# A change to a kernel

A Trainium2 kernel in Tile for eight cores. Each change is traced through the code before it is run; then its result is given, and at the end why.

## The inputs

From the reference program:

~~~python
kernel_name = 'mk_conv_preact_d2_conv_nchw512_r2_0f2770'
~~~

The reference program's inputs, by name, type and shape, before any split over the cores:

~~~text
x: bfloat16 [2, 256, 32, 32]
L0_conv_norm_w: bfloat16 [256]
L0_conv_norm_b: bfloat16 [256]
L0_conv_in_proj_w: bfloat16 [1024, 256]
L0_conv_conv_w: bfloat16 [512, 1, 4]
L0_conv_conv_b: bfloat16 [512]
L0_conv_x_proj_w: bfloat16 [48, 512]
L0_conv_dt_proj_w: bfloat16 [512, 16]
L0_conv_dt_proj_b: bfloat16 [512]
L0_conv_A_log: bfloat16 [512, 16]
L0_conv_D: bfloat16 [512]
L0_conv_out_proj_w: bfloat16 [256, 512]
L1_conv_qkv_w: bfloat16 [768, 256]
L1_conv_dw_w: bfloat16 [768, 1, 5, 5]
L1_conv_pw_w: bfloat16 [96, 8, 8]
L1_conv_proj_w: bfloat16 [256, 512]
L1_conv_bn_gamma: bfloat16 [256]
L1_conv_bn_beta: bfloat16 [256]
L1_conv_bn_mean: bfloat16 [256]
L1_conv_bn_var: bfloat16 [256]
~~~

## The kernel

This version passes the check below.

~~~python
import numpy as np
import ml_dtypes
import concourse.bass as bass
from concourse import mybir
from concourse.libnrt import PhysicalAddress, logical_to_physical_core_id
from concourse.replica_groups import get_dma_mask_from_physical
F32 = mybir.dt.float32
BF16 = mybir.dt.bfloat16
ACT = mybir.ActivationFunctionType
ALU = mybir.AluOpType
GROUP = ("core_b", "hbm")
TOKENS = 1024
FRONT = 512
SCAN = [(0, 512), (512, 384), (896, 128)]
BLOCKS = 16
SKEW = 6
DECAY = 2
POOL_PAIRS = [{1, 3}, {0, 2, 4}, {0, 1, 2, 3, 4}]
ENGINES = {mybir.EngineType.PE, mybir.EngineType.DVE, mybir.EngineType.Activation, mybir.EngineType.Pool}
def input_shard_spec():
    return {
        "x": ("core_a", None, None, None),
        "L0_conv_conv_w": (GROUP, None, None),
        "L0_conv_conv_b": (GROUP,),
        "L0_conv_x_proj_w": (None, GROUP),
        "L0_conv_dt_proj_w": (GROUP, None),
        "L0_conv_dt_proj_b": (GROUP,),
        "L0_conv_A_log": (GROUP, None),
        "L0_conv_D": (GROUP,),
        "L1_conv_qkv_w": (GROUP, None),
        "L1_conv_dw_w": (GROUP, None, None, None),
        "L1_conv_pw_w": (GROUP, None, None),
    }
def _tables():
    p = np.arange(128)
    ident = np.eye(128)
    gather = (np.arange(248)[None, :] == p[:, None] // 16 + 120).astype(np.float64)
    bd8 = (p[:, None] // 8 == p[None, :] // 8).astype(np.float64)
    hm = (p[:, None] // 8 == np.arange(16)[None, :]).astype(np.float64)
    center = np.concatenate([ident - 1 / 256, np.full((128, 128), -1 / 256)], axis=1)
    fold = (p[:, None] % 64 == np.arange(64)[None, :]).astype(np.float64)
    early = np.concatenate([ident, center, gather, bd8, hm, fold], axis=1).astype(ml_dtypes.bfloat16)
    k = np.arange(96)
    head, part, chan = k // 24, (k % 24) // 8, k % 8
    q = np.arange(128)
    late = []
    for m in range(2):
        for c in range(2):
            want = np.where(q < 64, *[(1, 2), (2, 0)][m])
            match = (4 * c + head[:, None] == (q[None, :] % 64) // 8) & (part[:, None] == want[None, :])
            late += [match, match & (chan[:, None] == q[None, :] % 8)]
    place = (head[:, None] == np.arange(32)[None, :] // 8) & (chan[:, None] == np.arange(32)[None, :] % 8)
    late = np.concatenate(late + [place], axis=1).astype(ml_dtypes.bfloat16)
    gm = (bd8 / 8192).astype(np.float32)
    rep = np.zeros((8, 128, 128))
    for core in range(8):
        mine = (p // 64 == core // 4)[:, None]
        rep[core] = mine * (p[:, None] % 16 == p[None, :] % 16)
    return early, late, gm, rep.astype(ml_dtypes.bfloat16)
def kernel(tc, ins, outs):
    nc = tc.nc
    early_np, late_np, gm_np, rep_np = _tables()
    tabs = {k: nc.inline_tensor(v, name=k + "_tab") for k, v in [("early", early_np), ("late", late_np), ("gm", gm_np), ("rep", rep_np)]}
    with (
        tc.sbuf_pool(name="per", bufs=1) as per,
        tc.sbuf_pool(name="work", bufs=2) as work,
        tc.psum_pool(name="ps", bufs=2) as psum,
    ):
        dtr = [per.tile([128, FRONT], mybir.dt.float32r, name=f"dtr{k}") for k in range(2)]
        bcr = [per.tile([128, 2 * FRONT], BF16, name=f"bcr{k}") for k in range(2)]
        last = len(SCAN) - 1
        yr = [per.tile([128, 8, n if k == last else n // 8], BF16, name=f"yr{k}") for k, (_, n) in enumerate(SCAN)]
        xs = [per.tile([128, 8, 2, n // 8], BF16, name=f"xs{k}") for k, (_, n) in enumerate(SCAN[:last])]
        x2g = [per.tile([128, 8, 2, 2, n // 8], BF16, name=f"x2g{k}") for k, (_, n) in enumerate(SCAN[:last])]
        stg = [per.tile([128, 8, 8], F32, name=f"stg{k}") for k in range(last)]
        x2r = per.tile([128, 8, 2, 128], BF16, name="x2r")
        attr = per.tile([128, 8, 128], BF16, name="attr")
        finr = per.tile([128, 2, 2, TOKENS], BF16, name="finr")
        landing = dict(dtr=dtr, bcr=bcr, yr=yr, xs=xs, x2g=x2g, stg=stg, x2r=x2r, attr=attr, finr=finr)
        received = [t[:] for t in dtr + bcr + yr + xs + x2g + stg + [x2r, attr, finr]]
        with tc.collective(replica_groups=[list(range(8))], shared_outs=received, sems=3 * len(SCAN) + 8) as cc:
            sems = list(cc.sems)
            def exchange(*pairs, **pattern):
                sem = sems.pop()
                inc = sum(cc.remote_dma_broadcast_einops(dst, src, remote_sem=sem, **pattern) for dst, src in pairs)
                cc.wait_inc(sem, inc, acquire=[dst for dst, _ in pairs])
            def collect(pieces):
                slots = [sems.pop() for _ in pieces]
                for arm in tc.SwitchCoreId([mybir.EngineType.Pool]):
                    first = arm.logical - arm.logical % 8
                    phys = [logical_to_physical_core_id(first + r, arm.node_id_4) for r in range(8)]
                    masks = [get_dma_mask_from_physical(p, phys[0]) for p in phys]
                    root = PhysicalAddress.from_phys(phys[0], node_id=arm.node_id_4)
                    me = arm.logical % 8
                    for (src, land), sem in zip(pieces, slots):
                        cc.remote_dma(land[:, 128 * me : 128 * me + 128], src, remote_sem=sem, pid=root.pnc, routing_id=root.rid, dma_engine_mask=masks[me])
                    if me == 0:
                        for (_, land), sem in zip(pieces, slots):
                            cc.wait_inc(sem, sum(m.bit_count() for m in masks), acquire=[land])
            with tc.manual_schedule(engines=ENGINES):
                _body(tc, nc, ins, outs[0], tabs, per, work, psum, exchange, collect, **landing)
def _body(tc, nc, ins, out, tabs, per, work, psum, exchange, collect, dtr, bcr, yr, xs, x2g, stg, x2r, attr, finr):
    V, S, G, T = nc.vector, nc.scalar, nc.gpsimd, nc.tensor
    def bank(tag, dtype=F32):
        width = 512 if dtype == F32 else 1024
        return psum.tile([128, width], dtype, name="b" + tag, tag=tag, bufs=1 if tag in "yz" else 2)
    xall = per.tile([128, 2, TOKENS], BF16, name="xall")
    xt = [xall[:, c, :] for c in range(2)]
    xsrc = ins["x"][0].rearrange("c h w -> c (h w)")
    nc.sync.dma_start(out=xt[0], in_=xsrc[0:128, :])
    S.dma_start(out=xt[1], in_=xsrc[128:256, :])
    early = per.tile([128, tabs["early"].shape[1]], BF16, name="early")
    nc.sync.dma_start(out=early[:], in_=tabs["early"][:, :])
    cuts = np.cumsum([0, 128, 256, 248, 128, 16, 64])
    ident, center, gath, bd8, hm, fold = [early[:, a:b] for a, b in zip(cuts[:-1], cuts[1:])]
    rows_a = per.tile([7, 128], BF16, name="rows_a")
    for k, name in enumerate(["norm_w", "norm_b"]):
        G.dma_start(out=rows_a[2 * k : 2 * k + 2, :], in_=ins["L0_conv_" + name][:].rearrange("(c p) -> c p", p=128))
    for k, name in enumerate(["conv_b", "dt_proj_b", "D"]):
        G.dma_start(out=rows_a[4 + k : 5 + k, :], in_=ins["L0_conv_" + name][:].unsqueeze(0))
    cw = per.tile([128, 4], BF16, name="cw")
    G.dma_start(out=cw[:], in_=ins["L0_conv_conv_w"][:, 0, :])
    gm = per.tile([128, 128], F32, name="gm")
    nc.sync.dma_start(out=gm[:], in_=tabs["gm"][:, :])
    pid = nc.sync.partition_id()
    wi = per.tile([128, 2, 256], BF16, name="wi")
    wi_src = ins["L0_conv_in_proj_w"][:, :].rearrange("(s q p) c -> q p s c", s=2, q=4)
    nc.sync.dma_start(out=wi[:], in_=wi_src[bass.ds(pid % 4, 1)].rearrange("a p s c -> (a p) s c"))
    wx = per.tile([48, 128], BF16, name="wx")
    nc.sync.dma_start(out=wx[:], in_=ins["L0_conv_x_proj_w"][:, :])
    rep = per.tile([128, 128], BF16, name="rep")
    nc.sync.dma_start(out=rep[:], in_=tabs["rep"][bass.ds(pid, 1), :, :].rearrange("a p c -> (a p) c"))
    wdt = per.tile([128, 16], BF16, name="wdt")
    nc.sync.dma_start(out=wdt[:], in_=ins["L0_conv_dt_proj_w"][:, :])
    alog = per.tile([16, 128], BF16, name="alog")
    nc.sync.dma_start(out=alog[:], in_=ins["L0_conv_A_log"][:, :].rearrange("(k d) n -> k (d n)", k=16))
    wo = per.tile([128, 2, 512], BF16, name="wo")
    nc.sync.dma_start(out=wo[:], in_=ins["L0_conv_out_proj_w"][:, :].rearrange("(c p) d -> p c d", p=128))
    late = per.tile([96, tabs["late"].shape[1]], BF16, name="late")
    nc.sync.dma_start(out=late[:], in_=tabs["late"][:, :])
    dwn = per.tile([96, 2, 25], BF16, name="dwn")
    pwn = per.tile([96, 2, 8], BF16, name="pwn")
    nc.sync.dma_start(out=dwn[:], in_=ins["L1_conv_dw_w"][:, 0, :, :].rearrange("(c p) a b -> p c (a b)", c=2))
    nc.sync.dma_start(out=pwn[:], in_=ins["L1_conv_pw_w"][:, :, :].rearrange("(c g) o i -> (g o) c i", c=2))
    wq = per.tile([96, 2, 256], BF16, name="wq")
    nc.sync.dma_start(out=wq[:], in_=ins["L1_conv_qkv_w"][:, :].rearrange("(c p) d -> p c d", p=96))
    rows_b = per.tile([8, 128], BF16, name="rows_b")
    for k, name in enumerate(["gamma", "beta", "mean", "var"]):
        nc.sync.dma_start(out=rows_b[2 * k : 2 * k + 2, :], in_=ins["L1_conv_bn_" + name][:].rearrange("(c p) -> c p", p=128))
    wp = per.tile([128, 2, 4, 2, 64], BF16, name="wp")
    for c in range(2):
        for g in range(2):
            nc.sync.dma_start(
                out=wp[:, c, :, 1 - g, :],
                in_=ins["L1_conv_proj_w"][128 * c : 128 * c + 128, 256 * g : 256 * g + 256].rearrange("p (j i) -> p j i", j=4))
    eps = per.tile([128, 1], F32, name="eps")
    V.memset(eps[:], 1e-5)
    tiny = per.tile([128, 1], F32, name="tiny")
    V.memset(tiny[:], 1e-15)
    half = per.tile([128, 8], F32, name="half")
    V.memset(half[:], -0.5)
    preload = per.tile([128, 1], F32, name="preload")
    euler = per.tile([128, 16], F32, name="euler")
    V.memset(euler[:], float(np.e))
    ones = per.tile([128, 1], BF16, name="ones")
    V.memset(ones[:], 1.0 / 256.0)
    minus = per.tile([128, 1], BF16, name="minus")
    V.memset(minus[:], -1.0 / 256.0)
    blank = per.tile([128, 512], BF16, name="blank")
    V.memset(blank[:], 0.0)
    xin = per.tile([128, TOKENS + 4], BF16, name="xin")
    V.memset(xin[:, 0:4], 0.0)
    warm = per.tile([128, 2], F32, name="warm")
    S.activation(warm[:, 0:1], eps[:], ACT.Abs_reciprocal_sqrt, bias=eps[:])
    grp, grp_v, grp_s, grp_g = [e.snap(e.partition_id() // 4) for e in [T, V, S, G]]
    def heat(n, tag="z", width=512):
        t = bank(tag)
        for _ in range(n):
            T.matmul(t[:, 0:width], blank[:, 0:128], blank[:, 0:width], start=True, stop=True)
    def put(t, views):
        col = 0
        for v in views:
            rows, width = v.shape[0], v.free_size()
            T.transpose(t[0:width, col : col + rows], v, ident[0:rows, 0:rows])
            col += rows
    def inverse_std(dst, low):
        S.activation(dst, low, ACT.Abs_reciprocal_sqrt, bias=eps[0 : low.shape[0], :], scale=-1.0)
    def group_sum(g, stats, first, final):
        T.matmul(g[:, 0:4], gm[:], stats, start=first, stop=final)
    def group_scale(g, name):
        low = per.tile([128, 2], F32, name=name + "v")
        mean = per.tile([128, 2], F32, name=name + "m")
        for c in range(2):
            V.tensor_scalar(low[:, c : c + 1], g[:, c : c + 1], g[:, c : c + 1], g[:, 2 + c : 3 + c], ALU.mult, ALU.subtract)
        scale = per.tile([128, 2], F32, name=name + "s")
        inverse_std(scale[:], low[:])
        V.tensor_copy(mean[:], g[:, 0:2])
        shift = per.tile([128, 2], F32, name=name + "t")
        return mean, scale, shift
    def group_shift(mean, scale, shift):
        V.scalar_tensor_tensor(shift[:], mean[:], -1.0, scale[:], ALU.mult, ALU.mult)
    def token_stats(src, sq, n):
        nb = n // 128
        st = bank("g")
        for w, pair in enumerate([src, sq]):
            for b in range(nb):
                for c in range(2):
                    T.matmul(st[:, nb * w + b : nb * w + b + 1], pair[c][:, 128 * b : 128 * b + 128], ones[:], start=(c == 0), stop=(c == 1))
        return st
    def token_scale(st, n, dst):
        m, nb = min(n, 128), max(n // 128, 1)
        var = work.tile([128, 4], F32, name="lnv")
        v = var[0:m, 0:nb]
        V.tensor_copy(v, st[0:m, 0:nb])
        yield
        V.tensor_tensor(v, v, v, ALU.mult)
        yield
        V.tensor_tensor(v, v, st[0:m, nb : 2 * nb], ALU.subtract)
        inverse_std(dst, v)
    def run(*steps):
        live = list(steps)
        while live:
            live = [g for g in live if next(g, live) is not live]
    def spread(cols, n):
        bc = bank("g")
        for b in range(n // 128):
            T.matmul(bc[:, 128 * b : 128 * b + 128], cols[:, b : b + 1].to_broadcast([128, 128]), ident, start=True, stop=True)
        return bc
    def centered(src, mats, n, tags):
        res = [bank(tag) for tag in tags]
        for o in range(2):
            for c in range(2):
                T.matmul(res[o][:, 0:n], mats(o, c), src[c], start=(c == 0), stop=(c == 1))
        return res
    img = [per.tile([128, 36, 36], BF16, name=f"img{m}") for m in range(2)]
    vT = per.tile([128, 8, 130], BF16, name="vT")
    taps = [per.tile([128, 25, 32], BF16, name=f"taps{m}") for m in range(2)]
    bnf = per.tile([128, 4, 2], F32, name="bnf")
    small = {}
    for m in range(2):
        flat = img[m][:].rearrange("p a b -> p (a b)")
        G.memset(flat[:, 0:74], 0.0)
        G.memset(flat[:, 70 : 70 + 36 * 33].rearrange("p (a b) -> p a b", b=36)[:, :, 0:4], 0.0)
        G.memset(flat[:, 36 * 34 - 2 :], 0.0)
    G.memset(vT[:, :, 128:130], 1.0)
    heat(7)
    xg = [per.tile([128, TOKENS], BF16, name=f"xg{c}") for c in range(2)]
    xc = per.tile([128, TOKENS], BF16, name="xc")
    sz = per.tile([128, TOKENS], BF16, name="sz")
    st1 = per.tile([128, 5], F32, name="st1")
    for c in range(2):
        V.tensor_scalar(xg[c][:], xt[c], 1.0, 0.0, ALU.mult, ALU.add, accum_out=st1[:, c : c + 1])
        part = slice(0, TOKENS if c == 0 else 704)
        S.activation((xc if c == 0 else sz)[:, part], xt[c][:, part], ACT.Square, accum_out=st1[:, 2 + c : 3 + c])
    half_x = xt[1][:, 704:]
    V.scalar_tensor_tensor(xin[:, 4 + 704 :], half_x, 1.0, half_x, ALU.mult, ALU.mult, accum_out=st1[:, 4:5])
    g = bank("g")
    group_sum(g, st1[:, 0:4], True, False)
    T.matmul(g[:, 3:4], gm[:], st1[:, 4:5], start=False, stop=True)
    m1, s1, _ = group_scale(g, "g1")
    heat(3)
    t = bank("y", BF16)
    put(t, [rows_a[:]])
    vec = per.tile([128, 7], F32, name="vec")
    vecb = per.tile([128, 7], BF16, name="vecb")
    S.copy(vecb[:], t[:, 0:7])
    S.copy(vec[:], t[:, 0:7])
    tw = bank("dt")
    for c in range(2):
        T.matmul(tw[:, 128 * c : 128 * c + 128], vecb[:, c : c + 1].to_broadcast([128, 128]), ident, start=True, stop=True)
    wrow = per.tile([128, 2, 128], BF16, name="wrow")
    S.copy(wrow[:].rearrange("p a b -> p (a b)"), tw[:, 0:256])
    cmat = per.tile([128, 2, 2, 128], BF16, name="cmat")
    for o in range(2):
        for c in range(2):
            G.tensor_tensor(cmat[:, o, c, :], wrow[:, o, :], center[:, 0:128] if o == c else center[:, 128:256], ALU.mult)
    wdr = per.tile([128, 8, 16], BF16, name="wdr")
    G.tensor_copy(wdr[:], wdt[:].unsqueeze(1).to_broadcast([128, 8, 16]))
    bounds = per.tile([128, 2, 2], F32, name="bounds")
    G.tensor_scalar(bounds[:, 0, :], vec[:, 2:4], -1.0, -10.0, ALU.mult, ALU.add)
    G.tensor_scalar(bounds[:, 1, :], vec[:, 2:4], -1.0, 10.0, ALU.mult, ALU.add)
    cdiag = per.tile([128, 5, 128], BF16, name="cdiag")
    cwf = per.tile([128, 4], F32, name="cwf")
    G.tensor_copy(cwf[:], cw[:])
    for k in range(4):
        G.tensor_scalar(cdiag[:, k, :], ident, cwf[:, k : k + 1], None, ALU.mult)
    bin_ = per.tile([128, 2], F32, name="bin")
    wxT = per.tile([128, 48], BF16, name="wxT")
    dtp = [per.tile([16, FRONT], mybir.dt.float32r, name=f"dtp{k}") for k in range(2)]
    bcp = [per.tile([16, 2, FRONT], BF16, name=f"bcp{k}") for k in range(2)]
    fr = [slice(FRONT * k, FRONT * k + FRONT) for k in range(2)]
    sq, pu, pz, st, bc, xl = {}, {}, {}, {}, {}, {}
    def apply_group(k):
        for c in range(2):
            V.tensor_scalar(xg[c][:, fr[k]], xt[c][:, fr[k]], m1[:, c : c + 1], s1[:, c : c + 1], ALU.subtract, ALU.mult)
        yield
        for c in range(2):
            V.tensor_scalar(xg[c][:, fr[k]], xg[c][:, fr[k]], 10.0, -10.0, ALU.min, ALU.max)
            yield
    def stats(k):
        st[k] = token_stats([xg[c][:, fr[k]] for c in range(2)], [q[:] for q in sq[k]], FRONT)
    def normalize(k):
        xl[k] = []
        for o in range(2):
            v = work.tile([128, FRONT], BF16, name=f"xl{o}")
            xl[k].append(v)
            V.tensor_tensor(v[:], pu[k][o][:], rrow[k][:], ALU.mult)
            yield
            V.tensor_scalar(v[:], v[:], bounds[:, 0, o : o + 1], bounds[:, 1, o : o + 1], ALU.max, ALU.min)
            yield
    rrow = {}
    def row(k):
        bc = spread(invb[k], FRONT)
        rrow[k] = work.tile([128, FRONT], BF16, name="rrow")
        S.copy(rrow[k][:], bc[:])
    def in_proj(k, s):
        for c in range(2):
            T.matmul(pz[k][s][:], wiT[:, 2 * s + c, :], xl[k][c][:], start=(c == 0), stop=(c == 1))
    def causal_conv(k, tag):
        pc = bank(tag)
        for j in range(4):
            T.matmul(pc[:], cdiag[:, j, :], xin[:, 1 + fr[k].start + j : 1 + fr[k].stop + j], start=(j == 0), stop=(j == 3))
        return pc
    def x_proj(k):
        pd = [bank(tag) for tag in "yzg"]
        for w in range(3):
            T.matmul(pd[w][0:16, :], wxT[:, 16 * w : 16 * w + 16], xc[:, fr[k]], start=True, stop=True)
        return pd
    def send_front(k):
        exchange((dtr[k][:], dtp[k][:]), repeat="R p f -> S (R p) f")
        exchange((bcr[k][:], bcp[k][:].rearrange("p a f -> p (a f)")), repeat="R p f -> S (R p) f")
    invb = [per.tile([128, 4], BF16, name=f"invb{k}") for k in range(2)]
    run(apply_group(0))
    sq[0] = [work.tile([128, FRONT], BF16, name="sq", bufs=4) for _ in range(2)]
    S.activation(sq[0][0][:], xg[0][:, fr[0]], ACT.Square)
    V.tensor_tensor(sq[0][1][:], xg[1][:, fr[0]], xg[1][:, fr[0]], ALU.mult)
    wiT = per.tile([128, 4, 128], BF16, name="wiT")
    t = bank("y", BF16)
    put(t, [wi[:, s, 128 * c : 128 * c + 128] for s in range(2) for c in range(2)])
    heat(3)
    stats(0)
    S.copy(wiT[:].rearrange("p a b -> p (a b)"), t[:, 0:512])
    pu[0] = centered([xg[c][:, fr[0]] for c in range(2)], lambda o, c: cmat[:, o, c, :], FRONT, ["dx", "dx"])
    run(apply_group(1), token_scale(st[0], FRONT, invb[0][:]))
    sq[1] = [work.tile([128, FRONT], BF16, name="sq", bufs=4) for _ in range(2)]
    for c in range(2):
        V.tensor_tensor(sq[1][c][:], xg[c][:, fr[1]], xg[c][:, fr[1]], ALU.mult)
    row(0)
    t = bank("y")
    for s in range(2):
        for c in range(2):
            T.matmul(t[:, s : s + 1], wiT[:, 2 * s + c, :], vecb[:, 2 + c : 3 + c], start=(c == 0), stop=(c == 1))
    V.tensor_copy(bin_[:], t[:, 0:2])
    t = bank("y", BF16)
    put(t, [wx[:]])
    V.tensor_copy(wxT[:], t[:, 0:48])
    stats(1)
    pu[1] = centered([xg[c][:, fr[1]] for c in range(2)], lambda o, c: cmat[:, o, c, :], FRONT, ["dt", "dt"])
    own = per.tile([128, 1], F32, name="own")
    V.tensor_reduce(own[:], rep[:, 0:16], mybir.AxisListType.X, ALU.add)
    t = bank("g", BF16)
    put(t, [wdr[:].rearrange("p a b -> p (a b)"), alog[:]])
    run(normalize(0), token_scale(st[1], FRONT, invb[1][:]))
    wdT = per.tile([128, 128], mybir.dt.float32r, name="wdT")
    V.tensor_scalar(wdT[:], t[:, 0:128], own[:], None, ALU.mult)
    nega = per.tile([128, 16], F32, name="nega")
    V.tensor_scalar(nega[:], t[:, 128:144], 82.5, None, ALU.min)
    G.tensor_tensor(nega[:], euler[:], nega[:], ALU.pow)
    G.tensor_scalar(nega[:], nega[:], -1.0, None, ALU.mult)
    sel = per.tile([128, 128, 16], BF16, name="sel")
    G.tensor_copy(sel[:], ident.unsqueeze(2).to_broadcast([128, 128, 16]))
    G.tensor_scalar(cdiag[:, 4, :], ident, vec[:, 6:7], None, ALU.mult)
    S.activation(warm[:, 1:2], invb[1][:, 0:1], ACT.Silu)
    heat(2)
    pz[0] = [bank("dx") for _ in range(2)]
    in_proj(0, 0)
    V.tensor_scalar(xin[:, 4 : 4 + FRONT], pz[0][0][:], bin_[:, 0:1], None, ALU.add)
    in_proj(0, 1)
    row(1)
    pc = causal_conv(0, "y")
    S.activation(xc[:, fr[0]], pc[:], ACT.Silu, bias=vec[:, 4:5])
    run(normalize(1))
    pz[1] = [bank("dt") for _ in range(2)]
    pd = x_proj(0)
    S.copy(dtp[0][:], pd[0][0:16, :])
    V.tensor_copy(bcp[0][:, 0, :], pd[1][0:16, :])
    S.copy(bcp[0][:, 1, :], pd[2][0:16, :])
    send_front(0)
    in_proj(1, 0)
    V.tensor_scalar(xin[:, 4 + FRONT : 4 + 2 * FRONT], pz[1][0][:], bin_[:, 0:1], None, ALU.add)
    in_proj(1, 1)
    for k in range(2):
        S.activation(sz[:, fr[k]], pz[k][1][:], ACT.Silu, bias=bin_[:, 1:2])
    masked = [per.tile([96, 2, 16, 8], BF16, name=f"pwm{m}") for m in range(2)]
    tap_lhs = [[late[:, 256 * (2 * m + c) : 256 * (2 * m + c) + 256] for c in range(2)] for m in range(2)]
    for m in range(2):
        for c in range(2):
            G.tensor_tensor(masked[m][:, c], pwn[:, c].unsqueeze(1).to_broadcast([96, 16, 8]), tap_lhs[m][c][:, 0:128].rearrange("p (a b) -> p a b", b=8), ALU.mult)
    pc = causal_conv(1, "z")
    S.activation(xc[:, fr[1]], pc[:], ACT.Silu, bias=vec[:, 4:5])
    S.activation(warm[:, 1:2], xc[:, TOKENS - 1 :], ACT.Softplus)
    for m in range(2):
        pt = bank("g")
        for c in range(2):
            T.matmul(pt[:, 0:32], masked[m][:, c].rearrange("p a b -> p (a b)"), late[:, 1024:1056], start=(c == 0), stop=(c == 1))
        for c in range(2):
            T.matmul(pt[:, 32:57], tap_lhs[m][c][:, 128:256], dwn[:, c, :], start=(c == 0), stop=(c == 1))
        small[m] = per.tile([128, 57], BF16, name=f"taps{m}s")
        V.tensor_copy(small[m][:], pt[:, 0:57])
    def make_taps(m):
        G.tensor_tensor(taps[m][:], small[m][:, 0:32].unsqueeze(1).to_broadcast([128, 25, 32]), small[m][:, 32:57].unsqueeze(2).to_broadcast([128, 25, 32]), ALU.mult)
    woT = per.tile([128, 4, 256], BF16, name="woT")
    wqT = per.tile([128, 2, 192], BF16, name="wqT")
    wqq = per.tile([128, 2, 128], BF16, name="wqq")
    wpT = per.tile([128, 4, 256], BF16, name="wpT")
    bns = per.tile([128, 2, 2], F32, name="bns")
    def late_weights():
        for dst, src in [(woT, lambda c, j: wo[:, c, 128 * j : 128 * j + 128]), (wpT, lambda c, j: wp[:, c, j].rearrange("p g i -> p (g i)"))]:
            for c in range(2):
                t = bank("g", BF16)
                put(t, [src(c, j) for j in range(4)])
                yield
                S.copy(dst[:, :, 128 * c : 128 * c + 128], t[:, 0:512].rearrange("p (j o) -> p j o", j=4))
        for c in range(2):
            t = bank("g", BF16)
            put(t, [wq[:, r, 128 * c : 128 * c + 128] for r in range(2)])
            yield
            src = t[:, 0:192].rearrange("p (h s i) -> p s h i", h=8, s=3)
            for s in range(2):
                S.copy(wqT[:, c, 64 * s : 64 * s + 64].rearrange("p (h i) -> p h i", h=8), src[:, s + 1])
                S.copy(wqq[:, c, 64 * s : 64 * s + 64].rearrange("p (h i) -> p h i", h=8), src[:, 2 - 2 * s])
        t = bank("g", BF16)
        put(t, [rows_b[:]])
        yield
        S.copy(bnf[:].rearrange("p a b -> p (a b)"), t[:, 0:8])
    dt = per.tile([128, TOKENS], BF16, name="dt")
    dtx = per.tile([128, TOKENS], BF16, name="dtx")
    brep = per.tile([128, TOKENS], BF16, name="brep")
    crep = per.tile([128, TOKENS], BF16, name="crep")
    def spread_bc(k):
        pr = [bank("g") for _ in range(2)]
        for w in range(2):
            T.matmul(pr[w][:], rep[:], bcr[k][:, w * FRONT : w * FRONT + FRONT], start=True, stop=True)
        return pr
    def steps_dt(k):
        pdt = bank("dt")
        T.matmul(pdt[:], wdT[:], dtr[k][:], start=True, stop=True)
        S.activation(dt[:, fr[k]], pdt[:], ACT.Softplus, bias=vec[:, 5:6])
    selw = sel[:].rearrange("p a b -> p (a b)")
    yg = per.tile([128, TOKENS], BF16, name="yg")
    x2 = per.tile([128, 2, TOKENS], BF16, name="x2")
    st2 = per.tile([128, len(SCAN), 4], F32, name="st2")
    oc = per.tile([128, 2, 128], BF16, name="oc")
    x2s = [per.tile([128, 2, 2, n // 8], BF16, name=f"x2s{k}") for k, (_, n) in enumerate(SCAN[:-1])]
    sts = [per.tile([128, 2, 4], F32, name=f"sts{k}") for k in range(len(SCAN) - 1)]
    last = len(SCAN) - 1
    def hold(n):
        for _ in range(1 if done_exp else 1 + n):
            yield
    def layer_tail(k):
        lo, n = SCAN[k]
        f = n // 8
        m = n if k == last else 2 * f
        po = bank("g")
        for c in range(2):
            for j in range(4):
                if k == last:
                    y = yr[k][:, bass.ds(grp * 4 + j, 1), :].rearrange("p a f -> p (a f)")
                else:
                    y = yr[k][:].rearrange("p (b j) f -> p b j f", b=2)[:, :, j, :]
                T.matmul(po[:, c * m : c * m + m], woT[:, j, 128 * c : 128 * c + 128], y, start=(j == 0), stop=(j == 3))
        yield from hold(1)
        V.tensor_scalar(oc[:, :, 0:m], po[:, 0 : 2 * m].rearrange("p (c f) -> p c f", c=2), 10.0, -10.0, ALU.min, ALU.max)
        yield from hold(3)
        q = work.tile([128, 2, 128], BF16, name="sq3")
        S.activation(q[:, :, 0:m], oc[:, :, 0:m], ACT.Square)
        yield
        st = bank("g")
        for w, (src, mean) in enumerate([(oc, ones), (oc, minus), (q, ones)]):
            for c in range(2):
                T.matmul(st[0:m, w : w + 1], src[:, c, 0:m], mean[:], start=(c == 0), stop=(c == 1))
        mid = bank("g")
        for o in range(2):
            for c in range(2):
                T.matmul(mid[:, o * m : o * m + m], center[:, 0:128] if o == c else center[:, 128:256], oc[:, c, 0:m], start=(c == 0), stop=(c == 1))
        yield from hold(1)
        inv = work.tile([128, 1], BF16, name="lni")
        var = work.tile([128, 1], F32, name="lnw")
        V.tensor_scalar(var[0:m, :], st[0:m, 0:1], st[0:m, 1:2], st[0:m, 2:3], ALU.mult, ALU.add)
        yield
        if done_exp:
            S.activation(inv[0:m, :], var[0:m, :], ACT.Abs_reciprocal_sqrt, bias=eps[0:m, :])
        else:
            V.tensor_scalar(var[0:m, :], var[0:m, :], 0.0, 1e-5, ALU.max, ALU.add)
            G.tensor_tensor(inv[0:m, :], var[0:m, :], half[0:m, 0:1], ALU.pow)
        yield from hold(3)
        bc = bank("g")
        T.matmul(bc[:, 0:m], inv[0:m, :].to_broadcast([m, 128]), ident[0:m, 0:m], start=True, stop=True)
        yield from hold(1)
        r = work.tile([128, 128], BF16, name="rrow2")
        S.copy(r[:, 0:m], bc[:, 0:m])
        if not done_exp:
            yield
        o2 = work.tile([128, 2, 128], BF16, name="o2")
        V.tensor_tensor(o2[:, :, 0:m], mid[:, 0 : 2 * m].rearrange("p (c f) -> p c f", c=2), r[:, 0:m].unsqueeze(1).to_broadcast([128, 2, m]), ALU.mult)
        if not done_exp:
            yield
        V.tensor_scalar(o2[:, :, 0:m], o2[:, :, 0:m], -10.0, None, ALU.max)
        pieces = []
        for c in range(2):
            if k == last:
                pieces.append((o2[:, c, 0:m], xt[c][:, lo : lo + n], x2[:, c, lo : lo + n], st2[:, k, c : c + 1], st2[:, k, 2 + c : 3 + c]))
            for b in range(2 if k < last else 0):
                pieces.append((o2[:, c, b * f : b * f + f], xs[k][:, 4 * b, c, :], x2s[k][:, b, c, :], sts[k][:, b, c : c + 1], sts[k][:, b, 2 + c : 3 + c]))
        for src, res, dst, acc, _ in pieces:
            V.scalar_tensor_tensor(dst, src, 10.0, res, ALU.min, ALU.add, accum_out=acc)
        yield "sums"
        yield from hold(2)
        for c, (_, _, dst, _, squares) in enumerate(pieces):
            q = work.tile([128, 128], BF16, name="sq2")
            if done_exp and (c or k < last):
                V.scalar_tensor_tensor(q[:, 0 : dst.free_size()], dst, 1.0, dst, ALU.mult, ALU.mult, accum_out=squares)
            else:
                S.activation(q[:, 0 : dst.free_size()], dst, ACT.Square, accum_out=squares)
        if k < last:
            flat = lambda t: t.rearrange("p b c f -> p (b c f)")
            exchange(
                (x2g[k][:].rearrange("p r b c f -> p r (b c f)"), flat(x2s[k][:])),
                (stg[k][:], sts[k][:].rearrange("p b x -> p (b x)")), repeat="R p f -> S p R f")
    def early_x2(k, g):
        return x2g[k][:, :, bass.ds(g, 1), :, :].rearrange("p r a c f -> p r (a c) f")
    blocks = [(k, i) for k in range(len(SCAN)) for i in range(BLOCKS)]
    pairs = {(k, j): per.tile([128, 2, SCAN[k][1]], BF16, name=f"h{k}_{j}") for k in range(2) for j in range(BLOCKS // 2)}
    for j in range(BLOCKS // 2):
        pairs[2, j] = pairs[0, j]
    hs = {(k, i): pairs[k, i // 2][:, i % 2, 0 : SCAN[k][1]] for k, i in blocks}
    py, left, aa, bs, us, ws = {}, {}, {}, {}, {}, {}
    spill = tc.dram_tile([128, TOKENS], BF16, name="spill")
    def spill_dtx(k):
        nc.sync.dma_start(out=spill[:, fr[k]], in_=dtx[:, fr[k]])
    def feed_b(k, i, direct=False):
        lo, n = SCAN[k]
        spread = k == 0 and i < 6
        pair = k, i - i % 2
        if i % 2 == 0:
            bs[pair] = work.tile([128, 2, 512], BF16, name="bb", bufs=SKEW // 2 + 2)
            if not direct:
                us[pair] = work.tile([128, 2, 512], BF16, name="u", bufs=3)
        b = bs[pair]
        if spread:
            p2 = bank("dx")
            T.matmul(p2[:, 0:n], selw[:, 128 * i : 128 * i + 128], dtx[:, lo : lo + n], start=True, stop=True)
            if direct:
                V.tensor_tensor(b[:, i % 2, 0:n], p2[:, 0:n], brep[:, lo : lo + n], ALU.mult)
                return
            S.copy(us[pair][:, i % 2, 0:n], p2[:, 0:n])
        else:
            nc.sync.dma_start(
                out=us[pair][:, i % 2, 0:n],
                in_=spill[8 * i : 8 * i + 8, lo : lo + n].unsqueeze(1).to_broadcast([8, 16, n]))
        if spread and i < 4:
            G.tensor_tensor(b[:, i % 2, 0:n], us[pair][:, i % 2, 0:n], brep[:, lo : lo + n], ALU.mult)
        elif i % 2:
            G.tensor_tensor(b[:, :, 0:n], us.pop(pair)[:, :, 0:n], brep[:, lo : lo + n].unsqueeze(1).to_broadcast([128, 2, n]), ALU.mult)
    def feed_a(k, i):
        lo, n = SCAN[k]
        p1 = bank("dt")
        T.matmul(p1[:, 0:n], selw[:, 128 * i : 128 * i + 128], dt[:, lo : lo + n], start=True, stop=True)
        a = work.tile([128, 512], F32, name="a", bufs=SKEW - DECAY + 2)
        S.activation(a[:, 0:n], p1[:, 0:n], ACT.Exp, scale=nega[:, i : i + 1])
        aa[k, i] = a
    def scan(k, i):
        n = SCAN[k][1]
        a, b = aa[k, i], bs[k, i - i % 2][:, i % 2, :]
        init = 0.0 if k == 0 else hs[k - 1, i][:, SCAN[k - 1][1] - 1 :]
        V.tensor_tensor_scan(hs[k, i], a[:, 0:n], b[:, 0:n], init, ALU.mult, ALU.add)
    def weigh(k, i):
        lo, n = SCAN[k]
        pool = i // 2 in POOL_PAIRS[k]
        w = work.tile([128, 2, 512], BF16, name="wg" if pool else "w", bufs=2 if pool else 3)
        (G if pool else V).tensor_tensor(w[:, :, 0:n], pairs[k, i // 2][:, :, 0:n], crep[:, lo : lo + n].unsqueeze(1).to_broadcast([128, 2, n]), ALU.mult)
        for q in range(2):
            ws[k, i - 1 + q] = w[:, q, 0:n]
    def gather(k, i):
        lo, n = SCAN[k]
        if k not in py:
            py[k] = bank("yz"[k % 2])
            left[k] = BLOCKS
            T.matmul(py[k][:, 0:n], cdiag[:, 4, :], xc[:, lo : lo + n], start=True, stop=False)
        left[k] -= 1
        T.matmul(py[k][:, 0:n], gath[:, 120 - 8 * i : 248 - 8 * i], ws.pop((k, i)), start=False, stop=(left[k] == 0))
    def gate(k):
        lo, n = SCAN[k]
        y = yg[:, lo : lo + n]
        V.tensor_tensor(y, py[k][:, 0:n], sz[:, lo : lo + n], ALU.mult)
        if k == last:
            exchange((yr[k][:], y), repeat="R p f -> S p R f")
        else:
            exchange((yr[k][:], y.rearrange("p (s f) -> p s f", s=8)), rearrange="R p S f -> S p R f")
    weights = late_weights()
    tails, due, done_exp = {}, {}, []
    make_taps(0)
    make_taps(1)
    steps_dt(0)
    pr = spread_bc(0)
    V.tensor_copy(brep[:, fr[0]], pr[0][:])
    S.activation(preload[:], brep[:, 0:1], ACT.Exp, scale=0.0)
    pd = x_proj(1)
    for i in range(DECAY):
        feed_a(0, i)
    V.tensor_tensor(dtx[:, fr[0]], dt[:, fr[0]], xc[:, fr[0]], ALU.mult)
    spill_dtx(0)
    feed_b(0, 0, True)
    V.tensor_copy(dtp[1][:], pd[0][0:16, :])
    feed_b(0, 1, True)
    V.tensor_copy(crep[:, fr[0]], pr[1][:])
    total = len(blocks) + SKEW + 1
    for step in range(total):
        at = lambda d: blocks[step - d] if 0 <= step - d < len(blocks) else None
        closing = at(SKEW + 1) and at(SKEW + 1)[1] == BLOCKS - 1
        if closing:
            for d in range(SKEW + 9, SKEW, -1):
                if at(d) in ws:
                    gather(*at(d))
        if at(0):
            if step >= 2:
                feed_b(*at(0))
        if at(DECAY) and step >= 2 * DECAY:
            feed_a(*at(DECAY))
            if at(DECAY) == blocks[-1]:
                S.activation(warm[:, 0:1], aa[blocks[-1]][:, 0:1], ACT.Abs_reciprocal_sqrt, bias=eps[:])
                done_exp.append(True)
        if at(SKEW):
            scan(*at(SKEW))
        if at(SKEW + 1) and at(SKEW + 1)[1] % 2 and at(SKEW + 1)[1] < BLOCKS - 1:
            weigh(*at(SKEW + 1))
        if at(SKEW) and at(SKEW)[1] == BLOCKS - 1:
            weigh(*at(SKEW))
        if at(SKEW) and at(SKEW)[1] == BLOCKS - 1:
            for d in range(SKEW + 8, SKEW + 1, -1):
                if at(d) in ws:
                    gather(*at(d))
                    if at(d)[0] < last:
                        heat(1, "dx")
        elif not closing:
            for d in [SKEW + 7, SKEW + 4]:
                if at(d) in ws and (at(d)[1] // 2 in POOL_PAIRS[at(d)[0]]) == (d == SKEW + 7):
                    gather(*at(d))
        if closing and at(SKEW + 1)[0] == last:
            gate(last)
        if at(SKEW + 2) and at(SKEW + 2)[0] < last and at(SKEW + 2)[1] == BLOCKS - 1:
            k = at(SKEW + 2)[0]
            gate(k)
            tails[k], due[k] = layer_tail(k), step + [5, 5][k]
        if step == 5:
            S.copy(bcp[1][:, 0, :], pd[1][0:16, :])
        if step == 6:
            S.copy(bcp[1][:, 1, :], pd[2][0:16, :])
            send_front(1)
        if step == 5:
            exchange(*[(xs[k][:], xall[:, :, lo : lo + n].rearrange("p c (s f) -> p c s f", s=8)) for k, (lo, n) in enumerate(SCAN[:-1])], rearrange="R p c S f -> S p R c f")
        if step == 10:
            pr = spread_bc(1)
            S.copy(brep[:, fr[1]], pr[0][:])
            S.copy(crep[:, fr[1]], pr[1][:])
        if step == 13:
            steps_dt(1)
        if step == 15:
            V.tensor_tensor(dtx[:, fr[1]], dt[:, fr[1]], xc[:, fr[1]], ALU.mult)
            spill_dtx(1)
        if step > 16:
            next(weights, None)
        if at(SKEW) and at(SKEW)[0] > 0:
            heat(1, "dx", [0, 512, 384][at(SKEW)[0]])
        for k in tails:
            if due[k] <= step < total - 2:
                next(tails[k], None)
                if k == 0:
                    next(tails[k], None)
    for _ in weights:
        pass
    for k in range(last - 1):
        run(tails[k])
    first, final = tails[last - 1], layer_tail(last)
    while next(first) != "sums":
        pass
    heat(3, "y")
    next(final)
    heat(3, "y")
    next(final)
    run(first)
    for _ in range(2):
        next(final)
    heat(2, "y")
    for _ in range(3):
        next(final)
    for k in range(last):
        V.tensor_reduce(st2[:, k, :], stg[k][:, :, bass.ds(grp_v * 4, 4)].rearrange("p r x -> p x r"), mybir.AxisListType.X, ALU.add)
    while next(final) != "sums":
        pass
    g2 = bank("dx")
    for k in range(last):
        group_sum(g2, st2[:, k, :], k == 0, False)
    heat(5, "y")
    run(final)
    group_sum(g2, st2[:, last, :], False, True)
    G.tensor_scalar(bns[:, 0, :], bnf[:, 3, :], 1e-5, None, ALU.add)
    G.tensor_tensor(bns[:, 0, :], bns[:, 0, :], half[:, 0:2], ALU.pow)
    G.tensor_tensor(bns[:, 0, :], bns[:, 0, :], bnf[:, 0, :], ALU.mult)
    G.tensor_tensor(bns[:, 1, :], bnf[:, 2, :], bns[:, 0, :], ALU.mult)
    G.tensor_tensor(bns[:, 1, :], bnf[:, 1, :], bns[:, 1, :], ALU.subtract)
    for k in range(last):
        lo, n = SCAN[k]
        for c in range(2):
            G.tensor_copy(x2[:, c, lo : lo + n].rearrange("p (r f) -> p r f", r=8), early_x2(k, grp_g)[:, :, c, :])
    exchange((x2r[:], x2[:].rearrange("p c (s f) -> p c s f", s=8)), rearrange="R p c S f -> S p R c f")
    m2, s2, t2 = group_scale(g2, "g2")
    heat(6, "dt")
    xn = xg
    qall = dtx
    kT = per.tile([128, 8, 128], BF16, name="kT")
    def scale_group(k):
        lo, n = SCAN[k]
        for c in range(2):
            dst = xn[c][:, lo : lo + n]
            src = x2[:, c, lo : lo + n]
            if k < last:
                dst, src = dst.rearrange("p (r f) -> p r f", r=8), early_x2(k, grp_v)[:, :, c, :]
            V.tensor_scalar(dst, src, m2[:, c : c + 1], s2[:, c : c + 1], ALU.subtract, ALU.mult)
    def project(m, k, tag):
        pq = bank(tag)
        for c in range(2):
            T.matmul(pq[:], (wqT, wqq)[m][:, c, 0:128], xn[c][:, 512 * k : 512 * k + 512], start=(c == 0), stop=(c == 1))
        dst = img[m][:, 2 + 16 * k : 18 + 16 * k, 2:34]
        src = pq[:].rearrange("p (a b) -> p a b", a=16)
        if k > m:
            V.tensor_copy(dst, src)
        else:
            S.copy(dst, src)
        return pq
    def conv(image, banks, split=1):
        stride = 2 * split
        for step in range(-(-25 // stride)):
            for r, m in image.items():
                for c in range(4):
                    tap = stride * step + 2 * (r // 2) * (split - 1) + c // 2
                    if tap >= 25:
                        continue
                    dy, dx = divmod(tap, 5)
                    y0 = 16 * (c % 2) + dy
                    T.matmul(
                        banks[r][32 * c : 32 * c + 32, :].rearrange("p (a b) -> p a b", a=16),
                        taps[m][32 * r : 32 * r + 32, tap, :],
                        img[m][32 * r : 32 * r + 32, y0 : y0 + 16, dx : dx + 32],
                        start=(step == 0), stop=(tap + stride >= 25), tile_position=(32 * r, 32 * c),
                    )
    def evacuate(banks, name, spare=()):
        parts = []
        for r, b in enumerate(banks):
            part = spare[r] if r < len(spare) else per.tile([128, 512], BF16, name=f"part{name}{r}")
            if r % 2:
                S.copy(part[:], b[:])
            else:
                V.tensor_copy(part[:], b[:])
            parts.append(part)
        return parts
    def turn(parts, tag):
        pk = bank(tag)
        for r in range(2):
            for b in range(4):
                col = 128 * b + 64 * r
                for w in range(r, len(parts), 2):
                    T.matmul(pk[:, col : col + 64], parts[w][:, 128 * b : 128 * b + 128], fold, start=(w == r), stop=(w + 2 >= len(parts)))
        return pk[:].rearrange("p (b r z i) -> p z b r i", b=4, r=2, z=2)
    def lanes(t, z):
        return t[:, 4 * z : 4 * z + 4, 0:64].rearrange("p b (r i) -> p b r i", r=2)
    def agg_query(k):
        pa = bank("dt")
        for r in range(2):
            T.matmul(pa[32 * r : 32 * r + 32, :], fold[:, 32 * k : 32 * k + 32], pq[r][:], start=True, stop=True, tile_position=(0, 32 * r))
        S.activation(qall[0:64, 512 * k : 512 * k + 512], pa[0:64, :], ACT.Relu)
    scale_group(0)
    project(0, 0, "dx")
    own_q = [project(1, 0, "y")]
    for k in range(1, len(SCAN)):
        scale_group(k)
    project(0, 1, "dx")
    own_q.append(project(1, 1, "z"))
    for k in range(2):
        pk = bank("g")
        for b in range(4):
            for c in range(2):
                T.matmul(pk[:, 128 * b : 128 * b + 128], xn[c][:, 128 * (4 * k + b) : 128 * (4 * k + b) + 128], wqT[:, c, 0:128], start=(c == 0), stop=(c == 1))
        pv = pk[:].rearrange("p (b c) -> p b c", b=4)
        V.tensor_scalar(kT[:, 4 * k : 4 * k + 4, 64:128], pv[:, :, 0:64], 0.0, None, ALU.max)
        S.copy(vT[:, 4 * k : 4 * k + 4, 64:128], pv[:, :, 64:128])
    for k in range(2):
        S.activation(qall[64:128, 512 * k : 512 * k + 512], own_q[k][64:128, :], ACT.Relu)
    V.memset(finr[:].bitcast(F32), 0.0)
    bx = [bank(tag) for tag in ["dx", "dx", "dt", "dt"]]
    conv({0: 0, 1: 0, 2: 1, 3: 1}, bx)
    pk_ = evacuate(bx[0:2], "k")
    pq = evacuate(bx[2:4], "q")
    bv = [bank(tag) for tag in ["g", "g", "y", "z"]]
    conv({0: 1, 1: 1, 2: 0, 3: 0}, bv, split=2)
    pv_ = evacuate(bv, "v", [t[:, fr[k]] for t in (sz, yg) for k in range(2)])
    pv = turn(pk_, "dx")
    for z in range(2):
        V.tensor_scalar(lanes(kT, z), pv[:, z], 0.0, None, ALU.max)
    for k in range(2):
        agg_query(k)
    pv = turn(pv_, "y")
    pks = bank("z")
    for b in range(8):
        T.matmul(pks[:, 0:2], kT[:, b, :], vT[:, b, 128:130], start=(b == 0), stop=(b == 7))
    ks = per.tile([128, 1], F32, name="ks")
    V.tensor_copy(ks[:], pks[:, 0:1])
    ksm = per.tile([128, 128], BF16, name="ksm")
    V.tensor_scalar(ksm[:], bd8, ks[:], None, ALU.mult)
    S.copy(lanes(vT, 0), pv[:, 0])
    V.tensor_copy(lanes(vT, 1), pv[:, 1])
    att = xc
    pden, pn, root = [bank("dx") for _ in range(2)], [], []
    T.matmul(pden[0][:], ksm[:], qall[:, 0:512], start=True, stop=True)
    pvk = bank("z")
    for b in range(8):
        T.matmul(pvk[:, 0:128], kT[:, b, :], vT[:, b, 0:128], start=(b == 0), stop=(b == 7))
    T.matmul(pden[1][:], ksm[:], qall[:, 512:1024], start=True, stop=True)
    vk = per.tile([128, 128], BF16, name="vk")
    V.tensor_tensor(vk[:], pvk[:, 0:128], bd8, ALU.mult)
    for k in range(2):
        pn.append(bank("dt"))
        T.matmul(pn[k][:], vk[:], qall[:, 512 * k : 512 * k + 512], start=True, stop=True)
    for k in range(2):
        root.append(work.tile([128, 512], F32, name="root"))
        S.activation(root[k][:], pden[k][:], ACT.Abs_reciprocal_sqrt, bias=tiny[:])
    V.tensor_tensor(root[0][:], root[0][:], root[0][:], ALU.mult)
    S.activation(root[1][:], root[1][:], ACT.Square)
    for k in range(2):
        V.tensor_tensor(att[:, 512 * k : 512 * k + 512], pn[k][:], root[k][:], ALU.mult)
    xb = per.tile([128, 2, 2, 128], BF16, name="xb")
    exchange((attr[:], att[:].rearrange("p (s f) -> p s f", s=8)), rearrange="R p S f -> S p R f")
    for b in range(2):
        for c in range(2):
            V.tensor_scalar(xb[:, b, c, :], x2r[:, 4 * b, c, :], bns[:, 1, c : c + 1], None, ALU.add)
    heat(8, "dx")
    fin = per.tile([128, 2, 2, 128], BF16, name="fin")
    for b in range(2):
        for c in range(2):
            pf = bank("g" if b == 0 else "yz"[c])
            for j in range(4):
                T.matmul(pf[:, 0:128], wpT[:, j, 128 * c : 128 * c + 128], attr[:, 4 * b + j, :], start=(j == 0), stop=(j == 3))
            V.scalar_tensor_tensor(fin[:, b, c, :], pf[:, 0:128], bns[:, 0, c : c + 1], xb[:, b, c, :], ALU.mult, ALU.add)
    collect([(fin[:, b, c, :], finr[:, b, c, :]) for b in range(2) for c in range(2)])
    for b in range(2):
        for c in range(2):
            nc.sync.dma_start(out=out[b, 128 * c : 128 * c + 128].rearrange("c h w -> c (h w)"), in_=finr[:, b, c, :])
~~~

## The check

Each version is built for the chip and then run in the instruction-level simulator with its race detector on. The run must end, and the outputs must be finite and agree with the reference within bounds. A version can fail by a data race, a semaphore race, a deadlock, NaN or inf, wrong values, a read of memory that it has not written, or a refusal by the build. The simulator fills memory that was never written with NaN and refuses most reads of bytes that still belong to an earlier tile. Tile gives a tile its slot at its first write; tiles of one tag take their slots in the order in which the code first writes them, while other ready work may be reordered; a deadlock over slots is found when the kernel is built.

## Change 1, to the kernel above

~~~diff
--- before.py
+++ after.py
@@ -109,6 +109,8 @@
     xsrc = ins["x"][0].rearrange("c h w -> c (h w)")
     nc.sync.dma_start(out=xt[0], in_=xsrc[0:128, :])
     S.dma_start(out=xt[1], in_=xsrc[128:256, :])
+    gm = per.tile([128, 128], F32, name="gm")
+    nc.sync.dma_start(out=gm[:], in_=tabs["gm"][:, :])
     early = per.tile([128, tabs["early"].shape[1]], BF16, name="early")
     nc.sync.dma_start(out=early[:], in_=tabs["early"][:, :])
     cuts = np.cumsum([0, 128, 256, 248, 128, 16, 64])
@@ -120,8 +122,6 @@
         G.dma_start(out=rows_a[4 + k : 5 + k, :], in_=ins["L0_conv_" + name][:].unsqueeze(0))
     cw = per.tile([128, 4], BF16, name="cw")
     G.dma_start(out=cw[:], in_=ins["L0_conv_conv_w"][:, 0, :])
-    gm = per.tile([128, 128], F32, name="gm")
-    nc.sync.dma_start(out=gm[:], in_=tabs["gm"][:, :])
     pid = nc.sync.partition_id()
     wi = per.tile([128, 2, 256], BF16, name="wi")
     wi_src = ins["L0_conv_in_proj_w"][:, :].rearrange("(s q p) c -> q p s c", s=2, q=4)
@@ -271,9 +271,11 @@
     wrow = per.tile([128, 2, 128], BF16, name="wrow")
     S.copy(wrow[:].rearrange("p a b -> p (a b)"), tw[:, 0:256])
     cmat = per.tile([128, 2, 2, 128], BF16, name="cmat")
-    for o in range(2):
-        for c in range(2):
-            G.tensor_tensor(cmat[:, o, c, :], wrow[:, o, :], center[:, 0:128] if o == c else center[:, 128:256], ALU.mult)
+    def make_cmat(e, o):
+        for c in range(2):
+            e.tensor_tensor(cmat[:, o, c, :], wrow[:, o, :], center[:, 0:128] if o == c else center[:, 128:256], ALU.mult)
+            yield
+    run(make_cmat(G, 0))
     wdr = per.tile([128, 8, 16], BF16, name="wdr")
     G.tensor_copy(wdr[:], wdt[:].unsqueeze(1).to_broadcast([128, 8, 16]))
     bounds = per.tile([128, 2, 2], F32, name="bounds")
@@ -306,7 +308,8 @@
             xl[k].append(v)
             V.tensor_tensor(v[:], pu[k][o][:], rrow[k][:], ALU.mult)
             yield
-            V.tensor_scalar(v[:], v[:], bounds[:, 0, o : o + 1], bounds[:, 1, o : o + 1], ALU.max, ALU.min)
+        for o in range(2):
+            V.tensor_scalar(xl[k][o][:], xl[k][o][:], bounds[:, 0, o : o + 1], bounds[:, 1, o : o + 1], ALU.max, ALU.min)
             yield
     rrow = {}
     def row(k):
@@ -339,28 +342,35 @@
     put(t, [wi[:, s, 128 * c : 128 * c + 128] for s in range(2) for c in range(2)])
     heat(3)
     stats(0)
-    S.copy(wiT[:].rearrange("p a b -> p (a b)"), t[:, 0:512])
     pu[0] = centered([xg[c][:, fr[0]] for c in range(2)], lambda o, c: cmat[:, o, c, :], FRONT, ["dx", "dx"])
-    run(apply_group(1), token_scale(st[0], FRONT, invb[0][:]))
+    mid = [work.tile([128, FRONT], BF16, name=f"mid{o}", bufs=1) for o in range(2)]
+    S.copy(mid[0][:], pu[0][0][:])
+    group = apply_group(1)
+    next(group)
+    run(token_scale(st[0], FRONT, invb[0][:]), make_cmat(V, 1))
+    run(group)
+    S.copy(mid[1][:], pu[0][1][:])
+    pu[0] = mid
     sq[1] = [work.tile([128, FRONT], BF16, name="sq", bufs=4) for _ in range(2)]
     for c in range(2):
         V.tensor_tensor(sq[1][c][:], xg[c][:, fr[1]], xg[c][:, fr[1]], ALU.mult)
     row(0)
+    S.copy(wiT[:].rearrange("p a b -> p (a b)"), t[:, 0:512])
+    stats(1)
+    t = bank("z", BF16)
+    put(t, [wx[:]])
+    V.tensor_copy(wxT[:], t[:, 0:48])
+    pu[1] = centered([xg[c][:, fr[1]] for c in range(2)], lambda o, c: cmat[:, o, c, :], FRONT, ["dt", "dt"])
+    run(normalize(0), token_scale(st[1], FRONT, invb[1][:]))
     t = bank("y")
     for s in range(2):
         for c in range(2):
             T.matmul(t[:, s : s + 1], wiT[:, 2 * s + c, :], vecb[:, 2 + c : 3 + c], start=(c == 0), stop=(c == 1))
     V.tensor_copy(bin_[:], t[:, 0:2])
-    t = bank("y", BF16)
-    put(t, [wx[:]])
-    V.tensor_copy(wxT[:], t[:, 0:48])
-    stats(1)
-    pu[1] = centered([xg[c][:, fr[1]] for c in range(2)], lambda o, c: cmat[:, o, c, :], FRONT, ["dt", "dt"])
     own = per.tile([128, 1], F32, name="own")
     V.tensor_reduce(own[:], rep[:, 0:16], mybir.AxisListType.X, ALU.add)
     t = bank("g", BF16)
     put(t, [wdr[:].rearrange("p a b -> p (a b)"), alog[:]])
-    run(normalize(0), token_scale(st[1], FRONT, invb[1][:]))
     wdT = per.tile([128, 128], mybir.dt.float32r, name="wdT")
     V.tensor_scalar(wdT[:], t[:, 0:128], own[:], None, ALU.mult)
     nega = per.tile([128, 16], F32, name="nega")
@@ -370,13 +380,12 @@
     sel = per.tile([128, 128, 16], BF16, name="sel")
     G.tensor_copy(sel[:], ident.unsqueeze(2).to_broadcast([128, 128, 16]))
     G.tensor_scalar(cdiag[:, 4, :], ident, vec[:, 6:7], None, ALU.mult)
-    S.activation(warm[:, 1:2], invb[1][:, 0:1], ACT.Silu)
-    heat(2)
     pz[0] = [bank("dx") for _ in range(2)]
     in_proj(0, 0)
     V.tensor_scalar(xin[:, 4 : 4 + FRONT], pz[0][0][:], bin_[:, 0:1], None, ALU.add)
+    row(1)
+    S.activation(warm[:, 1:2], rrow[1][:, 0:1], ACT.Silu)
     in_proj(0, 1)
-    row(1)
     pc = causal_conv(0, "y")
     S.activation(xc[:, fr[0]], pc[:], ACT.Silu, bias=vec[:, 4:5])
     run(normalize(1))
@@ -399,6 +408,10 @@
     pc = causal_conv(1, "z")
     S.activation(xc[:, fr[1]], pc[:], ACT.Silu, bias=vec[:, 4:5])
     S.activation(warm[:, 1:2], xc[:, TOKENS - 1 :], ACT.Softplus)
+    pd = x_proj(1)
+    V.tensor_copy(dtp[1][:], pd[0][0:16, :])
+    for w in range(2):
+        V.tensor_copy(bcp[1][:, w, :], pd[1 + w][0:16, :])
     for m in range(2):
         pt = bank("g")
         for c in range(2):
@@ -600,20 +613,19 @@
     weights = late_weights()
     tails, due, done_exp = {}, {}, []
     make_taps(0)
+    send_front(1)
     make_taps(1)
     steps_dt(0)
     pr = spread_bc(0)
     V.tensor_copy(brep[:, fr[0]], pr[0][:])
     S.activation(preload[:], brep[:, 0:1], ACT.Exp, scale=0.0)
-    pd = x_proj(1)
     for i in range(DECAY):
         feed_a(0, i)
     V.tensor_tensor(dtx[:, fr[0]], dt[:, fr[0]], xc[:, fr[0]], ALU.mult)
     spill_dtx(0)
-    feed_b(0, 0, True)
-    V.tensor_copy(dtp[1][:], pd[0][0:16, :])
-    feed_b(0, 1, True)
     V.tensor_copy(crep[:, fr[0]], pr[1][:])
+    for i in range(2):
+        feed_b(0, i, True)
     total = len(blocks) + SKEW + 1
     for step in range(total):
         at = lambda d: blocks[step - d] if 0 <= step - d < len(blocks) else None
@@ -652,11 +664,6 @@
             k = at(SKEW + 2)[0]
             gate(k)
             tails[k], due[k] = layer_tail(k), step + [5, 5][k]
-        if step == 5:
-            S.copy(bcp[1][:, 0, :], pd[1][0:16, :])
-        if step == 6:
-            S.copy(bcp[1][:, 1, :], pd[2][0:16, :])
-            send_front(1)
         if step == 5:
             exchange(*[(xs[k][:], xall[:, :, lo : lo + n].rearrange("p c (s f) -> p c s f", s=8)) for k, (lo, n) in enumerate(SCAN[:-1])], rearrange="R p c S f -> S p R c f")
         if step == 10:
~~~

### Trace

1. The hunks in order.
 (a) `gm` tile and its load move ahead of `early` on the sync queue.
 (b) The `cmat` build becomes a generator `make_cmat(e, o)`, and only `run(make_cmat(G, 0))` stays at the old place.
 (c) `normalize` does both multiplies, then both clamps, on `xl[k]`.
 (d) In the front part, the `wiT` copy moves behind `row(0)`; `mid0`/`mid1` (work pool, bufs=1) take over `pu[0]`; `make_cmat(V, 1)` runs beside `token_scale`; `apply_group(1)` is split by `next(group)`; the `wx` transpose moves to tag "z"; the `bin_` matmuls move behind `normalize(0)`.
 (e) The `warm` Silu and `heat(2)` are removed; `row(1)` moves before `in_proj(0, 1)`, and a Silu on `rrow[1]` is added.
 (f) `x_proj(1)` and its three evacuations move ahead of the `pt` banks.
 (g) `send_front(1)` moves between the two `make_taps`; the old `x_proj(1)` and `dtp[1]` copy go; `crep` precedes the two direct `feed_b` calls.
 (h) The copies of `bcp[1]` and `send_front(1)` leave steps 5 and 6 of the loop.

2. Hunk (a): `gm` is first read in `group_sum(g, st1[:, 0:4], True, False)`, far below the new load. The tile still has one writer. Nothing between needed the old place. Closed.

3. Hunk (b): who writes the four blocks of `cmat` now? `run(make_cmat(G, 0))` starts one generator, c=0 writes `cmat[:, 0, 0, :]`, yields, c=1 writes `cmat[:, 0, 1, :]`, yields, ends. So 2 of 4 blocks are written at this place. The blocks `cmat[:, 1, 0, :]` and `cmat[:, 1, 1, :]` have one remaining writer, `make_cmat(V, 1)` in hunk (d). Operands are legal: GpSimd and VectorE both read SBUF `wrow` and `center`. The open question is whether every read of o=1 follows that writer.

4. Hunk (d), readers of `cmat`. `centered` is an ordinary function, not a generator: `for o in range(2): for c in range(2): T.matmul(res[o][:, 0:n], mats(o, c), src[c], ...)`. Called as `pu[0] = centered(..., lambda o, c: cmat[:, o, c, :], FRONT, ["dx", "dx"])`, it emits at once:
 - o=0: `cmat[:, 0, 0, :]`, `cmat[:, 0, 1, :]`, both written by GpSimd.
 - o=1: `cmat[:, 1, 0, :]`, `cmat[:, 1, 1, :]` as stationary operands.
 Following in the text come `mid`, `S.copy(mid[0][:], pu[0][0][:])`, `group = apply_group(1)`, `next(group)`, and only then `run(token_scale(st[0], FRONT, invb[0][:]), make_cmat(V, 1))`. The write of o=1 stands after the matmuls that read it.

5. Could the dependence still be drawn from the write to the matmul? Dependences follow traced accesses in order: at the moment the o=1 matmuls are traced, the only writes to `cmat` are the two of o=0. The later VectorE writes become a write after a read, so they wait for the matmuls rather than the reverse. PE is also in `ENGINES` of `manual_schedule`, so its instructions keep the written order. The o=1 matmuls therefore read their weights first on every schedule.

6. Could those bytes have been written by anything else? `cmat` is a `per` tile with bufs=1 under its own name, allocated once; no other view or DMA names it. Its half o=1 (256 bf16 columns, 512 bytes per partition) is unwritten when read. The matmul with K=128 takes all of both blocks as weights, so this is not a corner of the tile. The result would go to `pu[0][1]`, on to `mid[1]`, then `xl[0][1]` and `in_proj(0, s)`. Finding: a read of never-written memory, first met at `centered` for half 0.

7. The second use, `pu[1] = centered(...)`, comes after `make_cmat(V, 1)` has ended, and reads all four blocks written. Only the half 0 call is wrong.

8. Remaining checks in (d). Is `t` overwritten before the delayed `S.copy(wiT...)`? `heat`, `spread` and `token_stats` hold their own locals, and `_body` assigns `t` next at `bank("z", BF16)`, after the copy. The "y" slot is reused by the `bin_` tile only after that copy. `wiT` is read first by those matmuls. Closed by the order of the lines.

9. Tag "g" with two slots runs: group sum, `st[0]`, `row(0)`, `st[1]`, the `wdr` bank, `row(1)`. `row(0)` needs the group sum bank, read by `group_scale` earlier; `st[1]` needs `st[0]`, read by `token_scale` earlier; `row(1)` needs `st[1]`, read beside `normalize(0)`. No new tile waits for a reader that is later in the text. The "dx" banks of `pu[0]` are both read by the `mid` copies before `pz[0]`.

10. `run(group)` resumes a generator after its first yield, so its two clamps follow. `normalize` fills `xl[k]` with two tiles before the clamp loop indexes `xl[k][o]`. Closed.

11. Hunk (e): `row(1)` needs `invb[1]`, written in the `token_scale(st[1], ...)` run. `rrow[1]` is written by `S.copy` before the Silu reads it. `rrow` has two work slots for k=0 and 1.

12. Hunk (f): `x_proj(1)` reads `xc[:, fr[1]]` after its activation. Its "y" bank follows `pd[0]` of `x_proj(0)`, its "z" bank follows `causal_conv(1, "z")`, whose reader is that activation. The evacuations are VectorE copies of fp32 PSUM to SBUF, with one PSUM input each.

13. Hunks (g), (h): `send_front(1)` follows the writes of `dtp[1]` and both halves of `bcp[1]`. It still pops two semaphores, once, in the same order on every core, and the step 5 exchange still pops one, so the total is unchanged. `crep` reads `pr[1]` from tag "g" and `feed_b(0, 0, True)` needs `brep`, written earlier.

14. Weighing: only one fault is found, and it is met on every schedule in the front part, before any exchange. The o=1 matmuls of half 0 take `cmat[:, 1, :, :]` before `make_cmat(V, 1)` writes it. The simulator fills such bytes with NaN, so NaN in `pu[0][1]` would be the consequence, but the read of unwritten memory comes first. The forecast is a failure by a read of never-written memory, with NaN as the next likeliest label.

Verdict before the run: it reads memory that it has not written, or goes out of bounds (chance of passing: 2 in 100).

### Result

The version read memory that it had not written, or went out of bounds.

~~~text
concourse.bass_interp.WorkerFailure: Worker process crashed during simulation: 1 (exit code 1), 2 (exit code 1), 3 (exit code 1), 4 (exit code 1), 5 (exit code 1), 6 (exit code 1), 7 (exit code 1), 8 (exit code 1)
Worker 1 raised RuntimeError: Attempt to read data for sbuf tensor cmat_255 (id: 66) accessed memory that's uninitialized
(The other workers' errors are in this exception's `raised`, and on stderr.)
~~~

## Trying a fix

Step 6 found it. The message's `cmat_255` is the tile `cmat`, whose o=1 half `make_cmat(V, 1)` writes only after `centered` for half 0 has read it. The repair traces that generator first, still beside `token_scale`, so VectorE keeps the work that the change gave it.

~~~diff
--- before.py
+++ after.py
@@ -343,10 +343,10 @@
     heat(3)
     stats(0)
+    group = apply_group(1)
+    next(group)
+    run(token_scale(st[0], FRONT, invb[0][:]), make_cmat(V, 1))
     pu[0] = centered([xg[c][:, fr[0]] for c in range(2)], lambda o, c: cmat[:, o, c, :], FRONT, ["dx", "dx"])
     mid = [work.tile([128, FRONT], BF16, name=f"mid{o}", bufs=1) for o in range(2)]
     S.copy(mid[0][:], pu[0][0][:])
-    group = apply_group(1)
-    next(group)
-    run(token_scale(st[0], FRONT, invb[0][:]), make_cmat(V, 1))
     run(group)
     S.copy(mid[1][:], pu[0][1][:])
~~~

All four blocks of `cmat` are now written before either call of `centered` reads them. The VectorE work placed first needs only `stats(0)` and `wrow`, both traced earlier, so no cycle of waits arises. No tile, bank or semaphore is added. What remains is a fault that the first one hid: the extra bf16 rounding in `mid`, or the earlier `send_front(1)`. Both look harmless, so a pass is likely. Chance of passing: 88 in 100.

The patched version passed the check.

The pass confirms that `cmat` is written in time and that no second fault of a checked kind shows; the patched version was not run on a chip. The patch cures the fault. It gives up `S.copy(mid[0][:], ...)` ahead of `inverse_std` on ScalarE. The forecast's "needs only `stats(0)` and `wrow`" is false: `next(group)` reads `xt`, `m1` and `s1`, and `make_cmat` reads `center`. No hunk was tested alone.

## Why change 1 failed

The code and the message give the deciding rule: bytes that a matmul takes as weights must be written, in traced order, before the matmul reads them. Before the change a plain nested loop on GpSimd wrote all four blocks of `cmat` ahead of the first `centered` call, which protected them.

A chip would be harmed too, by the code's order: the matmuls would use whatever SBUF held as centering weights, and `mid[1]` would carry it into `in_proj`.

The trace in hindsight. The forecast before the first run was right, in the label too. Steps 4 to 6 decided it, and they hold. The patched version keeps the bank and semaphore moves that steps 8 to 13 closed, and it passed with them in place.

To carry over. When a build of several blocks is split and part of it moves later, check for each block that its writer is emitted before every reader, and whether the reading helper emits all its instructions at the call or one part per `next`.
